# A change to a kernel

A Trainium2 kernel in raw Bass. Each change is traced through the code before it is run; then its result is given, and at the end why.

## The inputs

From the reference program:

~~~python
kernel_name = 'mk_gnn_preln_d1_gnn_r8_f48694'
_drawn_inputs = setup_inputs
def setup_inputs(seed: int=0):
    np.random.seed(seed)
    _w = jnp.asarray
    def _rec_inputs():
        import jax
        import jax.numpy as jnp
        _gk = jax.random.key(seed)
        x = -0.0003713 + 1 * jax.random.normal(jax.random.fold_in(_gk, 1), (12500, 128), jnp.float32)
        src = jax.random.randint(jax.random.fold_in(_gk, 2), (200000,), 0, 12500, jnp.int32)
        dst = jax.random.randint(jax.random.fold_in(_gk, 3), (200000,), 0, 12500, jnp.int32)
        _o = jnp.argsort(dst, stable=True)
        src = src[_o]
        dst = dst[_o]
        edge_attr_48 = -4.21973e-05 + 0.999841 * jax.random.normal(jax.random.fold_in(_gk, 11), (200000, 48), jnp.float32)
        return (x, src, dst, edge_attr_48)
    x, src, dst, edge_attr_48 = _rec_inputs()
    def _L0_gnn_setup():
        import jax, jax.numpy as jnp
        import numpy as np
        N_NODES = 12500
        N_EDGES = 200000
        NODE_DIM = 128
        EDGE_DIM = 48
        HID = 256
        OUT_DIM = 128
        IN_DIM = NODE_DIM + EDGE_DIM
        key = jax.random.key(seed)
        ks = jax.random.split(key, 10)
        def glorot(k, fan_in, fan_out):
            s = (6.0 / (fan_in + fan_out)) ** 0.5
            return jax.random.uniform(k, (fan_in, fan_out), jnp.float32, -s, s)
        return {'x': jax.random.normal(ks[0], (N_NODES, NODE_DIM), jnp.float32), 'edge_attr': jax.random.normal(ks[1], (N_EDGES, EDGE_DIM), jnp.float32), 'edge_index': jax.random.randint(ks[2], (2, N_EDGES), 0, N_NODES, jnp.int64), 'W1': glorot(ks[3], IN_DIM, HID), 'b1': jnp.zeros((HID,), jnp.float32), 'W2': glorot(ks[4], HID, HID), 'b2': jnp.zeros((HID,), jnp.float32), 'W3': glorot(ks[5], HID, OUT_DIM), 'b3': jnp.zeros((OUT_DIM,), jnp.float32)}
    _L0_gnn_all = _L0_gnn_setup()
    _L0_gnn_in = {k: v for k, v in _L0_gnn_all.items() if k in ('W1', 'b1', 'W2', 'b2', 'W3', 'b3')}
    del _L0_gnn_all
    return {'x': x, 'src': src, 'dst': dst, 'edge_attr_48': edge_attr_48, 'L0_gnn_W1': _L0_gnn_in['W1'], 'L0_gnn_b1': _L0_gnn_in['b1'], 'L0_gnn_W2': _L0_gnn_in['W2'], 'L0_gnn_b2': _L0_gnn_in['b2'], 'L0_gnn_W3': _L0_gnn_in['W3'], 'L0_gnn_b3': _L0_gnn_in['b3']}
def setup_inputs(seed=0):
    import zlib
    import numpy as np
    out = dict(_drawn_inputs(seed))
    spreads = {'L0_gnn_b1': (0.0, 0.273), 'L0_gnn_b2': (0.0, 0.1), 'L0_gnn_b3': (0.0, 0.1)}
    factors = {}
    for name, (base, spread) in spreads.items():
        noise = np.random.default_rng([zlib.crc32(name.encode()), seed]).standard_normal(out[name].shape)
        drawn = base * np.exp(spread * noise) if base else spread * noise
        out[name] = jnp.asarray(drawn.astype(out[name].dtype))
    for name, factor in factors.items():
        out[name] = (out[name] * factor).astype(out[name].dtype)
    return out
~~~

## The kernel

This version passes the check below. Parts that the changes do not touch are left out, as marked.

~~~python
from contextlib import ExitStack
import concourse.bass as bass
from concourse import mybir
ALU = mybir.AluOpType
ACT = mybir.ActivationFunctionType
AX = mybir.AxisListType
F32 = mybir.dt.float32
F32R = mybir.dt.float32r
I32 = mybir.dt.int32
def gnn_kernel(nc, x, dst, edge_attr, W1, b1, W2, b2, W3, b3, out):
    N, D = x.shape
    E, ED = edge_attr.shape
    HID = W1.shape[1]
    P = 128
    M = HID // P
    EPS = 1e-5
    PER = 4
    GROUP = P * PER
    NG = -(-E // GROUP)
    TAIL_P = (E - (NG - 1) * GROUP) // PER
    NPG = GROUP * N // E
    GPT = 14
    HALF = GPT // 2
    TILE = NPG * GPT
    TP = TILE // PER
    NT = -(-N // TILE)
    LAST_P = (N - (NT - 1) * TILE) // PER
    BANK = 512
    OVER = BANK - TILE
    WINDOW = 42
    REACH = (WINDOW - 1) / 2
    EARLY = 3
    SLACK = EARLY * NPG
    ROWS = 4
    FULL_ROWS = NG // P
    LAST_G = NG - FULL_ROWS * P
    FAR = float(1 << 20)
# ... lines 38 to 45 stand in the diff
        n = min(HALF, NG - g0)
        return n, min(n, NG - 1 - g0)
    def nodes_p(t):
        return LAST_P if isinstance(t, int) and t == NT - 1 else TP
    with ExitStack() as ctx:
        def sb(name, shape, dt=F32):
            return ctx.enter_context(nc.sbuf_tensor(name, shape, dt))
        def ps(name, shape, dt=F32):
            return ctx.enter_context(nc.psum_tensor(name, shape, dt))
        def sem(name):
            return ctx.enter_context(nc.semaphore(name))
        w1x_hi = sb("w1x_hi", [D, HID], F32R)
        w1x_lo = sb("w1x_lo", [D, HID], F32R)
        w1e_hi = sb("w1e_hi", [ROW2 + ED, HID], F32R)
        w1e_lo = sb("w1e_lo", [ROW2 + ED, HID], F32R)
        w2_hi = sb("w2_hi", [P, M, HID], F32R)
        w2_lo = sb("w2_lo", [P, M, HID], F32R)
        w3 = sb("w3", [P, M, D])
# ... lines 64 to 68 left out
        ident = sb("ident", [P, P])
        one = sb("one", [P, 1])
        window_i = sb("window_i", [P, WINDOW], I32)
        window = sb("window", [P, WINDOW])
        minus_half = sb("minus_half", [P, PER])
        dst_rows = sb("dst_rows", [P, ROWS, GROUP], I32)
# ... lines 75 to 84 stand in the diff
        raw = sb("raw", [P, 4, HALF, PER, ED])
# ... lines 86 to 92 stand in the diff
        stats = sb("stats", [P, PER, 6])
        meanvar = sb("meanvar", [P, 2, PER, 2])
        vareps = sb("vareps", [P, PER])
        rstd = sb("rstd", [P, 2, PER])
        nmr = sb("nmr", [P, 2, PER])
        xn = sb("xn", [P, 2, PER, D])
        resid = sb("resid", [P, 2, PER, D])
# ... lines 100 to 102 left out
        agg_hilo = sb("agg_hilo", [ROW2 + ED, TILE], F32R)
# ... lines 104 to 107 left out
        ones = resid[:, 1, 0, :]
        out_t = sb("out_t", [P, 2, PER, D])
        load_w = out_t[:, :, :, :].rearrange("p k q d -> p (k q d)")
        w2_in = load_w[:, 0:M * HID].rearrange("p (m n) -> p m n", m=M)
        w1x_in = load_w[:, M * HID:(M + 1) * HID]
# ... lines 113 to 121 stand in the diff
        tp = ps("tp", [P, BANK])
# ... lines 123 to 133 stand in the diff
        s_relrow = sem("rel_rows_ready")
        s_relT = sem("rel_transposed")
        s_rel = sem("rel_ready")
# ... lines 137 to 142 left out
        s_carry0 = sem("carry_zeroed")
        s_carry0_act = sem("carry_zeroed_by_act")
# ... lines 145 to 150 stand in the diff
        s_agg_hi = sem("agg_hi_ready")
        s_agg_lo = sem("agg_lo_ready")
        s_w_hi = sem("weights_hi_ready")
        s_w_lo = sem("weights_lo_ready")
        s_carried = sem("overhang_carried")
        s_x = [sem(f"x_loaded{k}") for k in range(2)]
        s_stats = sem("stats_ready")
        s_mv = sem("meanvar_ready")
        s_eps = sem("vareps_ready")
        s_rstd = sem("rstd_ready")
        s_nmr = sem("minus_mean_rstd_ready")
        s_plain = sem("resid_without_b3")
        s_xn = sem("xn_ready")
# ... lines 164 to 177 left out
        def wait(eng, s, count):
            if isinstance(count, int) and count <= 0:
# ... lines 180 to 186 stand in the diff
                    step(i + u, u)
            for i in range(LOOP_END, STEPS):
                step(i, i % 2)
        def where_invalid(eng, engine_type, body):
            eng.wait_ge(s_off, 1)
            _, (flag,) = nc.values_load_multi_w_load_instructions(
                any_invalid[0:1, 0:1], engines=[engine_type], min_val=0, max_val=NG,
                skip_runtime_bounds_check_because="it counts groups")
            with eng.If(flag):
                body()
        def has(i, lag, count):
            return not isinstance(i, int) or 0 <= i - lag < count
        def slot_turn(i, parity):
            return (i - parity) // 2 + 1
# ... lines 201 to 215 stand in the diff
                wait(sp, s_summed, 2 * (i - 2) + half + 1)
                e0 = (i * GPT + half * HALF) * GROUP
                sp.dma_start(raw[:, slot, 0:full].rearrange("p g j d -> p g (j d)"),
                             edge_attr[bass.ds(e0, full * GROUP), :].rearrange(
                                 "(g p j) d -> p g (j d)", p=P, j=PER)).then_inc(s_edges[slot], 16)
                if full < n:
                    sp.dma_start(raw[0:TAIL_P, slot, full].rearrange("p j d -> p (j d)"),
                                 edge_attr[E - TAIL_P * PER:E, :].rearrange(
                                     "(p j) d -> p (j d)", j=PER)).then_inc(s_edges[slot], 16)
            def load_x(t, parity):
                wait(sp, s_plain, t - 1)
                np_ = nodes_p(t)
                of = x[bass.ds(t * TILE, np_ * PER), :].rearrange("(q p) d -> p q d", q=PER)
                for a, b in ([(0, TP)] if np_ == TP else [(0, 96), (96, np_)]):
                    sp.dma_start(x_t[a:b, parity], of[a:b]).then_inc(s_x[parity], 16)
            def store(t, parity):
                sp.wait_ge(s_out, t + 1)
                np_ = nodes_p(t)
# ... lines 234 to 254 stand in the diff
                                 edge_attr[bass.ds(gr * GROUP, rows * PER), :].rearrange(
                                     "(p j) d -> p (j d)", j=PER)).then_inc(s_gen_raw, 16)
                load(0, P)
                with sp.Fori(1, NG - 1) as gr:
                    sp.wait_ge(s_gen_sum, gr * NT)
                    load(gr, P)
                sp.wait_ge(s_gen_sum, (NG - 1) * NT)
                load(NG - 1, TAIL_P)
            where_invalid(sp, mybir.EngineType.SP, general_loads)
# ... lines 264 to 270 stand in the diff
                if has(i, 2, NT):
                    store(i - 2, parity)
# ... lines 273 to 333 stand in the diff
                act.wait_ge(s_nmr, i + 1)
                wait(act, s_tp, i - 1)
                wait(act, s_plain, i - 1)
                for q in range(PER):
                    ln = act.activation(xn[0:np_, parity, q, :], x_t[0:np_, parity, q, :], ACT.Identity,
                                        bias=nmr[0:np_, parity, q:q + 1], scale=rstd[0:np_, parity, q:q + 1])
                ln.then_inc(s_xn, 1)
# ... lines 341 to 357 left out
            def activate1(t):
                n = PER * nodes_p(t)
                for m in range(M):
                    act.wait_ge(s_z1, M * t + m + 1)
                    wait(act, s_h1_lo, M * (t - 1) + m + 1)
# ... lines 363 to 365 left out
                    wait(act, s_z2, M * t)
                    act.activation(h1_hi[:, m, 0:n], h1[:, m, 0:n], ACT.Copy).then_inc(s_h1_hi, 1)
# ... lines 368 to 373 stand in the diff
                if has(i, 1, NT):
                    split_agg(i - 1)
                if has(i, 0, NT):
                    normalize(i, parity)
                if has(i, 2, NT):
# ... lines 379 to 384 stand in the diff
            links = [0]
            def link(*together):
                links[0] += len(together)
# ... lines 388 to 425 stand in the diff
                wait(dve, s_eps, i)
                wait(dve, s_nmr, i - 1)
                for q in range(PER):
                    st = dve.bn_stats(stats[0:np_, q, :], x_t[0:np_, parity, q, :])
                st.then_inc(s_stats, 1)
            def aggregate_stats(i, parity):
                np_ = nodes_p(i)
                for q in range(PER):
                    mv = dve.bn_aggr(meanvar[0:np_, parity, q, :], stats[0:np_, q, :])
                mv.then_inc(s_mv, 1)
                dve.wait_ge(s_mv, i + 1)
                wait(dve, s_rstd, i)
                dve.tensor_scalar(vareps[0:np_, :], meanvar[0:np_, parity, :, 1], EPS, None,
                                  ALU.add).then_inc(s_eps, 1)
            def shift_of_norm(i, parity):
                np_ = nodes_p(i)
                dve.wait_ge(s_rstd, i + 1)
                wait(dve, s_xn, i - 1)
                dve.scalar_tensor_tensor(nmr[0:np_, parity], meanvar[0:np_, parity, :, 0], -1.0,
                                         rstd[0:np_, parity], ALU.mult, ALU.mult).then_inc(s_nmr, 1)
            def onehot_of(i, parity, half):
                n, _ = groups_of(i, half)
                slot = 2 * parity + half
                cols = rel[:, :, :].rearrange("p g j -> p (g j)")[
                    :, bass.ds((i * GPT + half * HALF) * PER, n * PER)]
                return dve.tensor_tensor(onehot[:, slot, 0:n * PER, :],
                                         window[:, :].unsqueeze(1).broadcast_to([P, n * PER, WINDOW]),
                                         cols.unsqueeze(2).broadcast_to([P, n * PER, WINDOW]), ALU.is_equal)
# ... lines 454 to 479 stand in the diff
                def step_of(ins):
                    chain[0] += 1
                    ins.then_inc(s_gen_chain, 1)
                    dve.wait_ge(s_gen_chain, chain[0])
                def turn(rounds, into, shift, sign):
# ... lines 485 to 488 left out
                    dve.wait_ge(s_gen_relT, ROWS * (rounds + 1))
# ... lines 490 to 493 left out
                    step_of(ins)
                dve.wait_ge(s_relT, ROWS)
# ... lines 496 to 509 stand in the diff
                        "p g j -> p (g j)")).then_inc(s_gen_chain, 1)
                    with dve.Fori(0, NT) as n:
                        dve.wait_ge(s_gen_chain, gr * (2 * NT + 1) + 2 * n + 1 + before)
# ... lines 513 to 568 left out
            def add_b3(t, parity):
                np_ = nodes_p(t)
                dve.wait_ge(s_plain, t + 1)
                if isinstance(t, int) and t == 0:
                    dve.wait_ge(s_const, CONSTS)
                dve.tensor_tensor(resid[0:np_, parity], resid[0:np_, parity],
                                  b3r[0:np_, :].unsqueeze(1).broadcast_to([np_, PER, D]),
                                  ALU.add).then_inc(s_resid, 1)
            def finish(t, parity):
                np_ = nodes_p(t)
                dve.wait_ge(s_z3, t + 1)
                dve.wait_ge(s_resid, t + 1)
# ... lines 581 to 594 stand in the diff
                if has(i, 0, NT):
                    load_stats(i, parity)
                if has(i, 1, NT):
                    carry_over(i - 1, 1 - parity)
                if has(i, 0, NT):
                    dve.wait_ge(s_stats, i + 1)
# ... lines 601 to 604 left out
                if has(i, 1, NT):
                    relu_lo(i - 1)
# ... lines 607 to 614 stand in the diff
                    add_x(i - 1, 1 - parity)
# ... lines 616 to 618 left out
                if has(i, 2, NT):
                    finish(i - 2, parity)
# ... lines 621 to 644 stand in the diff
                        pe.wait_ge(s_gen_rows, ROWS * rounds + c + 1)
# ... lines 646 to 650 left out
                def group(gr, rows):
                    with pe.Fori(0, NT) as n:
                        pe.wait_ge(s_gen_raw, (gr + 1) * 16)
                        pe.wait_ge(s_gen_onehot, gr * NT + n + 1)
                        for j in range(PER):
                            mm = pe.matmul(z3[0:ED, :, :].rearrange("p q d -> p (q d)")[:, 0:TILE],
                                           gen_raw[0:rows, j, :], gen_onehot[0:rows, j, :],
                                           start=(j == 0), stop=(j == PER - 1))
                        mm.then_inc(s_gen_sum, 1)
# ... lines 660 to 662 left out
            def offsets_of(i):
                count = sum(groups_of(i, half)[0] for half in range(2))
                _, offsets = nc.values_load_multi_w_load_instructions(
                    offset_row[0:1, bass.ds(i * GPT, count)], engines=[mybir.EngineType.PE],
# ... lines 667 to 686 stand in the diff
                        pe.wait_ge(s_clear, i + 2)
                    for j in range(PER):
                        mm = pe.matmul(banks[0:ED, bass.ds(offsets[k], WINDOW)],
                                       raw[0:rows, slot, k, j, :], onehot[0:rows, slot, k * PER + j, :],
# ... lines 691 to 697 stand in the diff
                wait(pe, s_hT_lo, t)
                for q in range(PER):
                    tr = pe.transpose(tp[:, q * np_:(q + 1) * np_], xn[0:np_, parity, q, :],
                                      ident[0:np_, 0:np_])
                tr.then_inc(s_tp, 1)
            def layer1(t):
                n = PER * nodes_p(t)
                pe.wait_ge(s_hT_lo, t + 1)
                wait(pe, s_h1, M * t)
# ... lines 707 to 712 stand in the diff
                    pe.matmul(z1[:, m, 0:n], w1x_hi[:, cols], hT_hi[:, 0:n], start=True, stop=False)
                    pe.matmul(z1[:, m, 0:n], w1x_lo[:, cols], hT_hi[:, 0:n], start=False, stop=False)
# ... lines 715 to 746 left out
            def step(i, parity):
                if has(i, 1, NT):
                    layer1(i - 1)
                if has(i, -1, NT):
                    offsets = offsets_of(i + 1)
# ... lines 752 to 755 left out
                if has(i, -1, NT):
# ... lines 757 to 763 stand in the diff
    import numpy as _np
# ... lines 765 to 777 left out
~~~

## The check

Each version is built for the chip and then run in the instruction-level simulator with its race detector on. The run must end, and the outputs must be finite and agree with the reference within bounds. A version can fail by a data race, a semaphore race, a deadlock, NaN or inf, wrong values, a read of memory that it has not written, or a refusal by the build. The simulator fills memory that was never written with NaN and refuses most reads of bytes that still belong to an earlier tile.

## Change 1, to the kernel above

~~~diff
--- before.py
+++ after.py
@@ -38,8 +38,10 @@
     ROW2 = 64
     MAGIC = 1.5 * 2.0 ** 23
     assert N * GROUP == NPG * E and E % PER == 0 and N % PER == 0
+    assert (2 * HALF - EARLY) * PER * WINDOW >= PER * TILE
     assert WINDOW <= OVER and FULL_ROWS == ROWS - 1
     LOOP_FIRST, LOOP_END = 4, 24
+    WARM0, WARM1, WARM2 = 10, 6, 4
     STEPS = NT + 2
     def groups_of(i, half):
         g0 = i * GPT + half * HALF if isinstance(i, int) else 0
@@ -75,10 +77,12 @@
         rel_rows = sb("rel_rows", [P, ROWS, GROUP])
         farthest = sb("farthest", [P, ROWS])
         centre_i = sb("centre_i", [P, ROWS], I32)
+        first_i = sb("first_i", [P, ROWS], I32)
         g = {n: sb("g_" + n, [P, ROWS]) for n in (
-            "base", "middle", "centre", "drift", "ok1", "ok2", "ok3", "valid", "invalid",
-            "tile", "tilet", "tile_half", "pair", "parity", "offset", "offset2", "offset3",
-            "at_centre", "instead", "placed", "shift")}
+            "base", "middle", "minus_middle", "centre", "tilet", "tile", "tile_half", "pair", "parity",
+            "begin", "in_tile", "at_centre", "other", "if_before", "if_behind", "from_centre",
+            "drift", "place", "before", "behind", "moved1", "moved2", "moved3", "ok1", "ok2", "ok3",
+            "valid", "invalid", "far", "chosen", "placed", "shift")}
         rel = sb("rel", [P, NG, PER])
         offset_row = sb("offset_row", [1, ROWS * P], I32)
         any_invalid = sb("any_invalid", [1, 1], I32)
@@ -86,7 +90,7 @@
         onehot = sb("onehot", [P, 4, HALF * PER, WINDOW])
         agg_carry = sb("agg_carry", [ED, NT * TILE + OVER])
         POOL_ZEROS = 5 * TILE
-        ACT_ZEROS = (POOL_ZEROS, 16 * TILE, 22 * TILE, NT * TILE + OVER)
+        ACT_ZEROS = (POOL_ZEROS, 10 * TILE, 15 * TILE, 21 * TILE, NT * TILE + OVER)
         gen_onehot = onehot[:, 2:4].rearrange("p s e w -> p (s e w)")[:, 0:PER * TILE].rearrange(
             "p (j n) -> p j n", j=PER)
         x_t = sb("x_t", [P, 2, PER, D])
@@ -113,9 +117,8 @@
         w1e_in = load_w[0:ROW2 + ED, (M + 1) * HID:(M + 2) * HID]
         gen_rel = h[:, :, :].rearrange("p m n -> p (m n)")[:, 0:NG * PER].rearrange(
             "p (g j) -> p g j", j=PER)
-        tables = xn[:, :, :, :].rearrange("p k q d -> p (k q d)")
-        tile_cols = tables[:, 0:TILE]
-        tile_i = tables[:, TILE:2 * TILE].bitcast(I32)
+        tile_cols = xn[:, 1].rearrange("p q d -> p (q d)")[:, 0:TILE]
+        tile_i = resid[:, 1].rearrange("p q d -> p (q d)")[:, 0:TILE].bitcast(I32)
         gen_raw = resid[:, 0].rearrange("p q d -> p (q d)")[:, 0:PER * ED].rearrange("p (j d) -> p j d", j=PER)
         gen_cols = sb("gen_cols", [P, PER])
         agg_ps = ps("agg_ps", [P, 2, BANK])
@@ -123,11 +126,19 @@
         z1 = ps("z1", [P, M, BANK])
         z2 = ps("z2", [P, M, BANK])
         z3 = ps("z3", [P, PER, D])
-        row_banks = (z1[:, 0, :], z1[:, 1, :], z3[:, :, :].rearrange("p q d -> p (q d)"), tp[:, :])
+        row_banks = (z1[:, 0, :], z1[:, 1, :], z2[:, 0, :], z2[:, 1, :])
+        invalid_sum = z2[0:1, 1, 500:502]
+        s_weights = sem("weights_loaded")
         s_const = sem("const_loaded")
+        s_first = sem("first_dst_loaded")
+        s_dst0 = sem("first_dst_rows_loaded")
         s_dst = sem("dst_loaded")
         s_pool_const = sem("pool_const")
+        s_pool_zero = sem("pool_zero")
         s_idx = sem("index_step")
+        s_small0 = sem("first_offsets_placed")
+        s_small0T = sem("first_offsets_transposed")
+        s_off0 = sem("first_offsets_ready")
         s_small = sem("small_ready")
         s_smallT = sem("small_transposed")
         s_off = sem("offsets_ready")
@@ -145,6 +156,7 @@
         s_edges = [sem(f"edges_loaded{k}") for k in range(4)]
         s_onehot = sem("onehot_ready")
         s_summed = sem("half_summed")
+        s_summed_part = sem("part_of_half_summed")
         s_closed = sem("bank_closed")
         s_clear = sem("bank_clear")
         s_agg = sem("agg_ready")
@@ -180,7 +192,7 @@
                 return
             eng.wait_ge(s, count)
         def pipeline(eng, step):
-            for i in range(LOOP_FIRST):
+            for i in range(1, LOOP_FIRST):
                 step(i, i % 2)
             with eng.Fori(LOOP_FIRST, LOOP_END, 2) as i:
                 for u in range(2):
@@ -201,15 +213,9 @@
         @block.sync
         def _(sp):
             rows = dst[0:FULL_ROWS * P * GROUP].rearrange("(c r e) -> r c e", r=P, e=GROUP)
-            sp.dma_start(dst_rows[:, 0:FULL_ROWS, :], rows).then_inc(s_dst, 16)
             d0 = FULL_ROWS * P * GROUP
-            sp.dma_start(dst_rows[0:LAST_G - 1, FULL_ROWS, :],
-                         dst[d0:d0 + (LAST_G - 1) * GROUP].rearrange("(r e) -> r e", e=GROUP)).then_inc(s_dst, 16)
             n = TAIL_P * PER
-            sp.dma_start(dst_rows[LAST_G - 1:LAST_G, FULL_ROWS, 0:n],
-                         dst[E - n:E].rearrange("(r e) -> r e", r=1)).then_inc(s_dst, 16)
-            sp.dma_start(dst_rows[LAST_G - 1:LAST_G, FULL_ROWS, n:GROUP],
-                         dst[E - (GROUP - n):E].rearrange("(r e) -> r e", r=1)).then_inc(s_dst, 16)
+            last_rows = dst[d0:d0 + (LAST_G - 1) * GROUP].rearrange("(r e) -> r e", e=GROUP)
             def load_edges(i, parity, half):
                 n, full = groups_of(i, half)
                 slot = 2 * parity + half
@@ -234,21 +240,34 @@
                 to = out[bass.ds(t * TILE, np_ * PER), :].rearrange("(q p) d -> p q d", q=PER)
                 for a, b in ([(0, TP)] if np_ == TP else [(0, 96), (96, np_)]):
                     sp.dma_start(to[a:b], out_t[a:b, parity]).then_inc(s_stored[parity], 16)
-            sp.wait_ge(s_dst, 64)
-            for half in range(2):
-                load_edges(0, 0, half)
+            sp.dma_start(first_i[:, 0:FULL_ROWS], rows[:, :, 0], allow_slow_non_contiguous=True).then_inc(s_first, 16)
+            sp.dma_start(dst_rows[:, 0, :], rows[:, 0, :]).then_inc(s_dst0, 16)
+            sp.dma_start(first_i[0:LAST_G - 1, FULL_ROWS:ROWS], last_rows[:, 0:1],
+                         allow_slow_non_contiguous=True).then_inc(s_first, 16)
+            sp.dma_start(first_i[LAST_G - 1:LAST_G, FULL_ROWS:ROWS],
+                         dst[E - n:E - n + 1].rearrange("(r e) -> r e", r=1)).then_inc(s_first, 16)
+            load_edges(0, 0, 0)
+            sp.dma_start(dst_rows[:, 1:FULL_ROWS, :], rows[:, 1:FULL_ROWS, :]).then_inc(s_dst, 16)
+            sp.dma_start(dst_rows[0:LAST_G - 1, FULL_ROWS, :], last_rows).then_inc(s_dst, 16)
+            sp.dma_start(dst_rows[LAST_G - 1:LAST_G, FULL_ROWS, 0:n],
+                         dst[E - n:E].rearrange("(r e) -> r e", r=1)).then_inc(s_dst, 16)
+            sp.dma_start(dst_rows[LAST_G - 1:LAST_G, FULL_ROWS, n:GROUP],
+                         dst[E - (GROUP - n):E].rearrange("(r e) -> r e", r=1)).then_inc(s_dst, 16)
+            load_edges(0, 0, 1)
             load_x(0, 0)
-            sp.dma_start(w2_in, W2.rearrange("(m p) n -> p m n", p=P)).then_inc(s_const, 16)
-            sp.dma_start(w1x_in, W1[0:D, :]).then_inc(s_const, 16)
+            load_edges(1, 1, 0)
+            sp.dma_start(w2_in, W2.rearrange("(m p) n -> p m n", p=P)).then_inc(s_weights, 16)
+            sp.dma_start(w1x_in, W1[0:D, :]).then_inc(s_weights, 16)
             for a in (0, ROW2):
-                sp.dma_start(w1e_in[a:a + ED, :], W1[D:D + ED, :]).then_inc(s_const, 16)
-            sp.dma_start(w3[:, :, :], W3.rearrange("(m p) n -> p m n", p=P)).then_inc(s_const, 16)
+                sp.dma_start(w1e_in[a:a + ED, :], W1[D:D + ED, :]).then_inc(s_weights, 16)
+            load_edges(1, 1, 1)
             sp.dma_start(b1c[:, :], b1.rearrange("(m p) -> p m", p=P), allow_slow_non_contiguous=True).then_inc(s_const, 16)
             sp.dma_start(b2c[:, :], b2.rearrange("(m p) -> p m", p=P), allow_slow_non_contiguous=True).then_inc(s_const, 16)
             sp.dma_start(b3r[:, :], b3.rearrange("(r n) -> r n", r=1).broadcast_to([P, D])).then_inc(s_const, 16)
+            sp.dma_start(w3[:, :, :], W3.rearrange("(m p) n -> p m n", p=P)).then_inc(s_const, 16)
+            load_x(1, 1)
             for half in range(2):
-                load_edges(1, 1, half)
-            load_x(1, 1)
+                load_edges(2, 0, half)
             def general_loads():
                 def load(gr, rows):
                     sp.dma_start(gen_raw[0:rows].rearrange("p j d -> p (j d)"),
@@ -264,7 +283,7 @@
             def step(i, parity):
                 if has(i, -2, NT):
                     load_edges(i + 2, parity, 0)
-                if has(i, -1, NT) and not (isinstance(i, int) and i == 0):
+                if has(i, -1, NT):
                     load_x(i + 1, 1 - parity)
                 if has(i, -2, NT):
                     load_edges(i + 2, parity, 1)
@@ -273,61 +292,71 @@
             pipeline(sp, step)
             sp.wait_ge(s_stored[0], 16 * (NT // 2))
             sp.wait_ge(s_stored[1], 16 * (NT // 2 + 1))
-        CONSTS = 16 * 8
+        WEIGHTS, CONSTS = 16 * 4, 16 * 4
         @block.gpsimd
         def _(pool):
-            pool.memset(ones, 1.0).then_inc(s_pool_const, 1)
             pool.iota(window_i[:, :], pattern=[[1, WINDOW]], base=0, channel_multiplier=0).then_inc(s_pool_const, 1)
             pool.iota(centre_i[:, :], pattern=[[NPG * P, ROWS]], base=0,
                       channel_multiplier=NPG).then_inc(s_pool_const, 1)
-            pool.iota(tile_i[:, :], pattern=[[1, TILE]], base=0, channel_multiplier=0).then_inc(s_pool_const, 1)
-            pool.memset(minus_half[:, :], -0.5).then_inc(s_pool_const, 1)
-            pool.memset(one[:, :], 1.0).then_inc(s_pool_const, 1)
-            pool.memset(agg_hilo[:, :].bitcast(F32), 0.0).then_inc(s_pool_const, 1)
-            pool.memset(w1e_hi[:, :].bitcast(F32), 0.0).then_inc(s_pool_const, 1)
-            pool.memset(w1e_lo[:, :].bitcast(F32), 0.0).then_inc(s_pool_const, 1)
             pool.memset(zeros[:, :], 0.0).then_inc(s_pool_const, 1)
-            pool.wait_ge(s_pool_const, 10)
+            pool.memset(ones, 1.0).then_inc(s_pool_const, 1)
+            pool.wait_ge(s_pool_const, 4)
             pool.affine_select(out=ident[:, :], in_=ones, compare_op=ALU.is_equal, fill=0.0, base=0,
                                pattern=[[-1, P]], channel_multiplier=1).then_inc(s_pool_const, 1)
+            pool.memset(one[:, :], 1.0).then_inc(s_pool_const, 1)
+            pool.memset(minus_half[:, :], -0.5).then_inc(s_pool_const, 1)
+            pool.wait_ge(s_pool_const, 5)
+            pool.wait_ge(s_small0, 1)
+            pool.memset(agg_hilo[:, :].bitcast(F32), 0.0).then_inc(s_pool_zero, 1)
+            pool.memset(w1e_hi[:, :].bitcast(F32), 0.0).then_inc(s_pool_zero, 1)
+            pool.memset(w1e_lo[:, :].bitcast(F32), 0.0).then_inc(s_pool_zero, 1)
+            pool.iota(tile_i[:, :], pattern=[[1, TILE]], base=0, channel_multiplier=0).then_inc(s_pool_zero, 1)
             pool.memset(agg_carry[:, 0:POOL_ZEROS], 0.0).then_inc(s_carry0, 1)
+            def rstd_of(i, parity):
+                np_ = nodes_p(i)
+                pool.wait_ge(s_eps, i + 1)
+                wait(pool, s_xn, i - 1)
+                wait(pool, s_nmr, i - 1)
+                pool.tensor_tensor(rstd[0:np_, parity], vareps[0:np_, :], minus_half[0:np_, :],
+                                   ALU.pow).then_inc(s_rstd, 1)
             def step(i, parity):
                 if has(i, 0, NT):
-                    np_ = nodes_p(i)
-                    pool.wait_ge(s_eps, i + 1)
-                    wait(pool, s_xn, i - 1)
-                    wait(pool, s_nmr, i - 1)
-                    pool.tensor_tensor(rstd[0:np_, parity], vareps[0:np_, :], minus_half[0:np_, :],
-                                       ALU.pow).then_inc(s_rstd, 1)
+                    rstd_of(i, parity)
+            pool.wait_ge(s_pool_const, 7)
+            rstd_of(0, 0)
             pipeline(pool, step)
         @block.scalar
         def _(act):
             def clear_bank(k):
                 act.activation(agg_ps[0:ED, k, :], zeros[0:ED, :].broadcast_to([ED, BANK]),
                                ACT.Copy).then_inc(s_clear, 1)
-            act.wait_ge(s_pool_const, 10)
+            act.wait_ge(s_pool_const, 3)
             act.activation(silu_try[:, :], zeros[:, :], ACT.Silu)
             def clear_carry(k):
                 a, b = ACT_ZEROS[k:k + 2]
                 act.activation(agg_carry[:, a:b], zeros[0:ED, :].broadcast_to([ED, b - a]),
                                ACT.Copy).then_inc(s_carry0_act, 1)
-            for k in range(2):
-                clear_bank(k)
-            clear_carry(0)
-            for c in range(ROWS):
+            def rel_of(c):
                 n = P if c < FULL_ROWS else LAST_G
                 act.wait_ge(s_relT, c + 1)
                 act.activation(rel[:, c * P:c * P + n, :],
                                row_banks[c].rearrange("p (j r) -> p r j", j=PER)[:, 0:n, :],
                                ACT.Copy).then_inc(s_rel, 1)
+            for k in range(2):
+                clear_bank(k)
+            clear_carry(0)
+            rel_of(0)
             clear_carry(1)
-            act.wait_ge(s_const, CONSTS)
+            clear_carry(2)
+            for c in range(1, ROWS):
+                rel_of(c)
+            act.wait_ge(s_weights, WEIGHTS)
             act.activation(w2_hi[:, :, :].rearrange("p m n -> p (m n)"), w2_in.rearrange("p m n -> p (m n)"),
                            ACT.Copy).then_inc(s_w_hi, 1)
             act.activation(w1x_hi[:, :], w1x_in, ACT.Copy).then_inc(s_w_hi, 1)
+            act.wait_ge(s_pool_zero, 3)
             for a in (0, ROW2):
                 act.activation(w1e_hi[a:a + ED, :], w1e_in[a:a + ED, :], ACT.Copy).then_inc(s_w_hi, 1)
-            clear_carry(2)
             def normalize(i, parity):
                 np_ = nodes_p(i)
                 act.wait_ge(s_x[parity], 16 * slot_turn(i, parity) + (16 if np_ != TP else 0))
@@ -368,6 +397,8 @@
             def step(i, parity):
                 if has(i, 1, NT):
                     relu(i - 1)
+                if isinstance(i, int) and i == 1:
+                    clear_carry(3)
                 if has(i, 1, NT - 2):
                     act.wait_ge(s_carried, i)
                     clear_bank(1 - parity)
@@ -379,6 +410,7 @@
                     activate2(i - 2)
                 if has(i, 1, NT):
                     activate1(i - 1)
+            normalize(0, 0)
             pipeline(act, step)
         @block.vector
         def _(dve):
@@ -388,38 +420,59 @@
                 for ins in together:
                     ins.then_inc(s_idx, 1)
                 dve.wait_ge(s_idx, links[0])
-            to_tile = (
-                lambda node: dve.tensor_scalar(g["tilet"][:, :], node[:, :], 0.5 - TILE / 2, 1.0 / TILE,
-                                               ALU.add, ALU.mult),
-                lambda: dve.tensor_scalar(g["tile"][:, :], g["tilet"][:, :], MAGIC, -MAGIC, ALU.add, ALU.add),
-                lambda: dve.tensor_scalar(g["tile_half"][:, :], g["tile"][:, :], 0.5, -0.25, ALU.mult, ALU.add),
-                lambda: dve.tensor_scalar(g["pair"][:, :], g["tile_half"][:, :], MAGIC, -MAGIC, ALU.add, ALU.add),
-                lambda: dve.scalar_tensor_tensor(g["parity"][:, :], g["pair"][:, :], -2.0, g["tile"][:, :],
-                                                 ALU.mult, ALU.add),
-                lambda node: dve.scalar_tensor_tensor(g["offset"][:, :], g["tile"][:, :], -float(TILE), node[:, :],
-                                                      ALU.mult, ALU.add),
-                lambda: dve.scalar_tensor_tensor(g["offset2"][:, :], g["parity"][:, :], float(BANK), g["offset"][:, :],
-                                                 ALU.mult, ALU.add))
-            link(*[dve.memset(tile[:, :], 0) for tile in (g["base"], g["middle"], farthest)])
-            dve.wait_ge(s_pool_const, 11)
+            link(*[dve.memset(tile[:, :], 0) for tile in (g["base"], farthest)])
+            dve.wait_ge(s_pool_const, 2)
             link(dve.tensor_scalar(window[:, :], window_i[:, :], -REACH, None, ALU.add),
                  dve.tensor_copy(g["centre"][:, :], centre_i[:, :]))
-            for step_of_tile in to_tile:
-                link(step_of_tile(g["centre"]) if step_of_tile in (to_tile[0], to_tile[5]) else step_of_tile())
-            link(dve.tensor_copy(g["at_centre"][:, :], g["offset2"][:, :]))
-            dve.wait_ge(s_dst, 64)
+            link(dve.tensor_scalar(g["tilet"][:, :], g["centre"][:, :], 0.5 - TILE / 2, 1.0 / TILE,
+                                   ALU.add, ALU.mult))
+            link(dve.tensor_scalar(g["tile"][:, :], g["tilet"][:, :], MAGIC, -MAGIC, ALU.add, ALU.add))
+            link(dve.tensor_scalar(g["tile_half"][:, :], g["tile"][:, :], 0.5, -0.25, ALU.mult, ALU.add),
+                 dve.tensor_scalar(g["begin"][:, :], g["tile"][:, :], float(TILE), None, ALU.mult))
+            link(dve.tensor_scalar(g["pair"][:, :], g["tile_half"][:, :], MAGIC, -MAGIC, ALU.add, ALU.add),
+                 dve.tensor_tensor(g["in_tile"][:, :], g["centre"][:, :], g["begin"][:, :], ALU.subtract))
+            link(dve.scalar_tensor_tensor(g["parity"][:, :], g["pair"][:, :], -2.0, g["tile"][:, :],
+                                          ALU.mult, ALU.add))
+            link(dve.tensor_scalar(g["if_before"][:, :], g["parity"][:, :], -2.0 * BANK, float(BANK + TILE),
+                                   ALU.mult, ALU.add),
+                 dve.tensor_scalar(g["if_behind"][:, :], g["parity"][:, :], -2.0 * BANK, float(BANK - TILE),
+                                   ALU.mult, ALU.add),
+                 dve.scalar_tensor_tensor(g["at_centre"][:, :], g["parity"][:, :], float(BANK), g["in_tile"][:, :],
+                                          ALU.mult, ALU.add))
             row_sets = ((P, slice(0, FULL_ROWS)), (LAST_G, slice(FULL_ROWS, ROWS)))
-            link(*[dve.tensor_copy(g["base"][0:r, c], dst_rows[0:r, c, 0]) for r, c in row_sets])
-            link(dve.tensor_scalar(g["middle"][:, :], g["base"][:, :], REACH, None, ALU.add))
-            for c in range(ROWS):
+            dve.wait_ge(s_first, 48)
+            link(*[dve.tensor_copy(g["base"][0:r, c], first_i[0:r, c]) for r, c in row_sets])
+            link(dve.tensor_scalar(g["middle"][:, :], g["base"][:, :], REACH, None, ALU.add),
+                 dve.tensor_tensor(g["drift"][:, :], g["base"][:, :], g["centre"][:, :], ALU.subtract),
+                 dve.tensor_tensor(g["place"][:, :], g["base"][:, :], g["begin"][:, :], ALU.subtract))
+            def rows_of(c):
                 r = P if c < FULL_ROWS else LAST_G
                 dve.tensor_scalar(rel_rows[0:r, c, :], dst_rows[0:r, c, :], g["middle"][0:r, c:c + 1], None,
                                   ALU.subtract).then_inc(s_relrow, 1)
-            dve.wait_ge(s_relrow, ROWS)
-            for r, c in row_sets:
-                last = dve.tensor_reduce(farthest[0:r, c], rel_rows[0:r, c, :], AX.X, ALU.max,
+            def reduce_of(r, c):
+                return dve.tensor_reduce(farthest[0:r, c], rel_rows[0:r, c, :], AX.X, ALU.max,
                                          apply_absolute_value=True)
-            link(last)
+            dve.wait_ge(s_dst0, 16)
+            link(dve.tensor_scalar(rel_rows[:, 0, :], dst_rows[:, 0, :], g["middle"][:, 0:1], None, ALU.subtract),
+                 dve.scalar_tensor_tensor(g["before"][:, :], g["place"][:, :], 0.0, g["if_before"][:, :],
+                                          ALU.is_lt, ALU.mult),
+                 dve.scalar_tensor_tensor(g["behind"][:, :], g["place"][:, :], float(TILE), g["if_behind"][:, :],
+                                          ALU.is_ge, ALU.mult),
+                 dve.tensor_scalar(g["ok1"][:, :], g["drift"][:, :], -float(SLACK), None, ALU.is_ge))
+            link(reduce_of(P, slice(0, 1)),
+                 dve.tensor_tensor(g["moved2"][:, :], g["drift"][:, :], g["before"][:, :], ALU.add),
+                 dve.scalar_tensor_tensor(g["ok2"][:, :], g["drift"][:, :], float(SLACK), g["ok1"][:, :],
+                                          ALU.is_le, ALU.mult))
+            link(dve.tensor_tensor(g["moved3"][:, :], g["moved2"][:, :], g["behind"][:, :], ALU.add),
+                 dve.scalar_tensor_tensor(g["ok3"][:, :], g["base"][:, :], 0.0, g["ok2"][:, :],
+                                          ALU.is_ge, ALU.mult))
+            link(dve.scalar_tensor_tensor(g["valid"][:, 0:1], farthest[:, 0:1], REACH, g["ok3"][:, 0:1],
+                                          ALU.is_le, ALU.mult))
+            dve.scalar_tensor_tensor(g["placed"][:, 0:1], g["moved3"][:, 0:1], g["valid"][:, 0:1],
+                                     g["at_centre"][:, 0:1], ALU.mult, ALU.add).then_inc(s_small0, 1)
+            link(dve.tensor_scalar(g["far"][:, 0:1], g["valid"][:, 0:1], -FAR, FAR, ALU.mult, ALU.add))
+            dve.tensor_scalar(rel_rows[:, 0, :], rel_rows[:, 0, :], g["far"][:, 0:1], None,
+                              ALU.add).then_inc(s_relrow, 1)
             def load_stats(i, parity):
                 np_ = nodes_p(i)
                 dve.wait_ge(s_x[parity], 16 * slot_turn(i, parity) + (16 if np_ != TP else 0))
@@ -454,26 +507,41 @@
             def make_onehot(i, parity, half):
                 wait(dve, s_summed, 2 * (i - 2) + half + 1)
                 onehot_of(i, parity, half).then_inc(s_onehot, 1)
-            link(dve.tensor_tensor(g["drift"][:, :], g["base"][:, :], g["centre"][:, :], ALU.subtract), to_tile[0](g["base"]))
-            link(dve.tensor_scalar(g["ok1"][:, :], g["drift"][:, :], -float(SLACK), None, ALU.is_ge), to_tile[1]())
-            link(dve.scalar_tensor_tensor(g["ok2"][:, :], g["drift"][:, :], float(SLACK), g["ok1"][:, :],
-                                          ALU.is_le, ALU.mult), to_tile[2]())
-            link(dve.scalar_tensor_tensor(g["ok3"][:, :], g["base"][:, :], 0.0, g["ok2"][:, :],
-                                          ALU.is_ge, ALU.mult), to_tile[3]())
-            link(dve.scalar_tensor_tensor(g["valid"][:, :], farthest[:, :], REACH, g["ok3"][:, :],
-                                          ALU.is_le, ALU.mult), to_tile[4]())
-            link(to_tile[5](g["base"]))
-            link(dve.tensor_scalar(g["invalid"][:, :], g["valid"][:, :], -1.0, 1.0, ALU.mult, ALU.add),
-                 to_tile[6]())
-            link(dve.tensor_tensor(g["instead"][:, :], g["invalid"][:, :], g["at_centre"][:, :], ALU.mult),
-                 dve.tensor_tensor(g["offset3"][:, :], g["offset2"][:, :], g["valid"][:, :], ALU.mult))
-            dve.tensor_tensor(g["placed"][:, :], g["offset3"][:, :], g["instead"][:, :], ALU.add).then_inc(s_small, 1)
+            def weights_lo():
+                dve.wait_ge(s_w_hi, 4)
+                dve.wait_ge(s_pool_zero, 4)
+                for lo, whole, hi in (
+                        (w2_lo[:, :, :].rearrange("p m n -> p (m n)"), w2_in.rearrange("p m n -> p (m n)"),
+                         w2_hi[:, :, :].rearrange("p m n -> p (m n)")),
+                        (w1x_lo[:, :], w1x_in, w1x_hi[:, :]),
+                        (w1e_lo[0:ED, :], w1e_in[0:ED, :], w1e_hi[0:ED, :])):
+                    dve.tensor_tensor(lo, whole, hi.bitcast(F32), ALU.subtract).then_inc(s_w_lo, 1)
+            dve.wait_ge(s_small0T, 1)
+            dve.tensor_copy(offset_row[:, 0:P], z3[0:1, 0, :]).then_inc(s_off0, 1)
             dve.wait_ge(s_rel, 1)
             make_onehot(0, 0, 0)
+            make_onehot(0, 0, 1)
+            dve.wait_ge(s_dst, 64)
+            for c in range(1, ROWS):
+                rows_of(c)
+            make_onehot(1, 1, 0)
+            load_stats(0, 0)
+            dve.wait_ge(s_stats, 1)
+            aggregate_stats(0, 0)
+            make_onehot(1, 1, 1)
+            dve.wait_ge(s_relrow, ROWS)
+            link(reduce_of(P, slice(1, FULL_ROWS)), reduce_of(LAST_G, slice(FULL_ROWS, ROWS)))
+            shift_of_norm(0, 0)
+            link(dve.scalar_tensor_tensor(g["valid"][:, 1:ROWS], farthest[:, 1:ROWS], REACH, g["ok3"][:, 1:ROWS],
+                                          ALU.is_le, ALU.mult))
+            link(dve.tensor_tensor(g["chosen"][:, 1:ROWS], g["moved3"][:, 1:ROWS], g["valid"][:, 1:ROWS], ALU.mult),
+                 dve.tensor_scalar(g["invalid"][:, :], g["valid"][:, :], -1.0, 1.0, ALU.mult, ALU.add))
+            dve.tensor_tensor(g["placed"][:, 1:ROWS], g["chosen"][:, 1:ROWS], g["at_centre"][:, 1:ROWS],
+                              ALU.add).then_inc(s_small, 1)
+            weights_lo()
             dve.wait_ge(s_smallT, 1)
-            dve.tensor_copy(offset_row[:, :], z3[0:1, :, :].rearrange("p q d -> p (q d)"))
-            dve.tensor_reduce(any_invalid[:, :], tp[0:1, 0:2], AX.X, ALU.max).then_inc(s_off, 1)
-            make_onehot(0, 0, 1)
+            dve.tensor_copy(offset_row[:, P:], z3[0:1, 1:ROWS, :].rearrange("p q d -> p (q d)"))
+            dve.tensor_reduce(any_invalid[:, :], invalid_sum, AX.X, ALU.max).then_inc(s_off, 1)
             dve.wait_ge(s_rel, ROWS)
             def general_path():
                 chain = [0]
@@ -496,14 +564,14 @@
                 step_of(dve.tensor_scalar(g["ok1"][:, :], g["valid"][:, :], FAR, None, ALU.mult))
                 step_of(dve.scalar_tensor_tensor(g["shift"][:, :], g["invalid"][:, :], FAR, g["middle"][:, :],
                                                  ALU.mult, ALU.add))
+                dve.wait_ge(s_pool_zero, 4)
                 step_of(dve.tensor_copy(tile_cols, tile_i))
                 dve.wait_ge(s_carry0, 1)
                 dve.wait_ge(s_carry0_act, len(ACT_ZEROS) - 1)
                 turn(0, gen_rel, g["ok1"], ALU.add)
-                dve.wait_ge(s_onehot, 2)
+                dve.wait_ge(s_onehot, 4)
                 turn(1, rel, g["shift"], ALU.subtract)
-                for half in range(2):
-                    step_of(onehot_of(0, 0, half))
+                dve.wait_ge(s_summed_part, 1)
                 before = chain[0]
                 def group(gr):
                     dve.tensor_copy(gen_cols[:, :], gen_rel[:, bass.ds(gr, 1), :].rearrange(
@@ -581,14 +649,6 @@
                 wait(dve, s_stored[parity], 16 * (slot_turn(t, parity) - 1))
                 dve.tensor_tensor(out_t[0:np_, parity], z3[0:np_, :, :], resid[0:np_, parity],
                                   ALU.add).then_inc(s_out, 1)
-            def weights_lo():
-                dve.wait_ge(s_w_hi, 4)
-                for lo, whole, hi in (
-                        (w2_lo[:, :, :].rearrange("p m n -> p (m n)"), w2_in.rearrange("p m n -> p (m n)"),
-                         w2_hi[:, :, :].rearrange("p m n -> p (m n)")),
-                        (w1x_lo[:, :], w1x_in, w1x_hi[:, :]),
-                        (w1e_lo[0:ED, :], w1e_in[0:ED, :], w1e_hi[0:ED, :])):
-                    dve.tensor_tensor(lo, whole, hi.bitcast(F32), ALU.subtract).then_inc(s_w_lo, 1)
             def step(i, parity):
                 if has(i, 2, NT):
                     h1_lo_part(i - 2, 0)
@@ -607,8 +667,6 @@
                     agg_lo(i - 1)
                 if has(i, 0, NT):
                     shift_of_norm(i, parity)
-                if isinstance(i, int) and i == 0:
-                    weights_lo()
                 if has(i, -1, NT):
                     make_onehot(i + 1, 1 - parity, 0)
                 if has(i, 1, NT):
@@ -621,24 +679,27 @@
             pipeline(dve, step)
         @block.tensor
         def _(pe):
-            pe.wait_ge(s_pool_const, 11)
+            pe.wait_ge(s_pool_const, 6)
             n_groups = [P] * FULL_ROWS + [LAST_G]
-            for c, r in enumerate(n_groups):
+            def turn_rows(c):
+                r = n_groups[c]
                 pe.wait_ge(s_relrow, c + 1)
                 for j in range(PER):
                     tr = pe.transpose(row_banks[c][:, j * P:j * P + r],
                                       rel_rows[0:r, c, :].rearrange("r (p j) -> r j p", j=PER)[:, j, :],
                                       ident[0:r, 0:r])
                 tr.then_inc(s_relT, 1)
-            pe.wait_ge(s_small, 1)
-            pe.wait_ge(s_rel, ROWS)
-            for c in range(ROWS):
-                pe.matmul(z3[0:1, c, :], g["placed"][:, c:c + 1], ident[:, :], start=True, stop=True)
-            for c in range(FULL_ROWS):
-                pe.matmul(tp[0:1, 0:1], g["invalid"][:, c:c + 1], one[:, :],
-                          start=(c == 0), stop=(c == FULL_ROWS - 1))
-            pe.matmul(tp[0:1, 1:2], g["invalid"][0:LAST_G, FULL_ROWS:ROWS], one[0:LAST_G, :],
-                      start=True, stop=True, skip_group_check=True).then_inc(s_smallT, 1)
+            for _ in range(WARM0):
+                pe.matmul(tp[:, 0:P], ident[:, :], ident[:, :], start=True, stop=True)
+            pe.wait_ge(s_small0, 1)
+            pe.matmul(z3[0:1, 0, :], g["placed"][:, 0:1], ident[:, :], start=True, stop=True).then_inc(s_small0T, 1)
+            turn_rows(0)
+            for k in range(WARM1):
+                pe.matmul(tp[0:ED, 0:WINDOW], ident[:, 0:ED], ident[:, 0:WINDOW], start=True, stop=True)
+                pe.matmul(tp[ROW2:ROW2 + ED, 0:WINDOW], ident[:, 0:ED], ident[:, 0:WINDOW], start=True, stop=True,
+                          tile_position=(0, ROW2))
+            for k in range(WARM2):
+                pe.matmul(tp[:, 0:P], ident[:, :], ident[:, :], start=True, stop=True)
             def general_path():
                 for rounds in range(2):
                     for c, r in enumerate(n_groups):
@@ -667,20 +728,18 @@
                     min_val=0, max_val=2 * BANK - WINDOW,
                     skip_runtime_bounds_check_because="valid groups lie within SLACK of their tile")
                 return offsets
-            pe.wait_ge(s_off, 1)
-            first_offsets = offsets_of(0)
-            where_invalid(pe, mybir.EngineType.PE, general_path)
             banks = agg_ps[:, :, :].rearrange("p k n -> p (k n)")
             pe.wait_ge(s_clear, 2)
             def sum_tile(i, parity, offsets):
                 sum_groups(i, parity, 0, offsets[0:HALF])
                 sum_groups(i, parity, 1, offsets[HALF:])
-            def sum_groups(i, parity, half, offsets):
+            def sum_groups(i, parity, half, offsets, a=0, b=HALF):
                 n, full = groups_of(i, half)
                 slot = 2 * parity + half
-                pe.wait_ge(s_edges[slot], 16 * slot_turn(i, parity) + (16 if full < n else 0))
-                pe.wait_ge(s_onehot, 2 * i + half + 1)
-                for k in range(n):
+                if a == 0:
+                    pe.wait_ge(s_edges[slot], 16 * slot_turn(i, parity) + (16 if full < n else 0))
+                    pe.wait_ge(s_onehot, 2 * i + half + 1)
+                for k in range(a, min(b, n)):
                     group = half * HALF + k
                     rows = P if k < full else TAIL_P
                     if group == GPT - EARLY and has(i, -1, NT):
@@ -691,7 +750,10 @@
                                        start=False, stop=True, skip_group_check=True)
                     if group == EARLY - 1 and has(i, 1, NT):
                         mm.then_inc(s_closed, 1)
-                mm.then_inc(s_summed, 1)
+                if b < HALF:
+                    mm.then_inc(s_summed_part, 1)
+                else:
+                    mm.then_inc(s_summed, 1)
             def transposes(t, parity):
                 np_ = nodes_p(t)
                 pe.wait_ge(s_xn, t + 1)
@@ -707,6 +769,7 @@
                 if isinstance(t, int) and t == 0:
                     pe.wait_ge(s_w_lo, 3)
                     pe.wait_ge(s_w_hi, 4)
+                    pe.wait_ge(s_weights, WEIGHTS)
                     pe.wait_ge(s_const, CONSTS)
                 for m in range(M):
                     cols = slice(m * P, (m + 1) * P)
@@ -757,7 +820,26 @@
                     sum_tile(i + 1, 1 - parity, offsets)
                 if has(i, 1, NT):
                     layer2(i - 1)
-            sum_tile(0, 0, first_offsets)
+            pe.wait_ge(s_off0, 1)
+            offsets = offsets_of(0)
+            sum_tile(0, 0, offsets)
+            offsets = offsets_of(1)
+            for c in range(1, ROWS):
+                turn_rows(c)
+            sum_groups(1, 1, 0, offsets[0:HALF])
+            sum_groups(1, 1, 1, offsets[HALF:], 0, HALF - EARLY)
+            transposes(0, 0)
+            pe.wait_ge(s_small, 1)
+            for c in range(1, ROWS):
+                pe.matmul(z3[0:1, c, :], g["placed"][:, c:c + 1], ident[:, :], start=True, stop=True)
+            pe.wait_ge(s_rel, ROWS)
+            for c in range(FULL_ROWS):
+                pe.matmul(invalid_sum[:, 0:1], g["invalid"][:, c:c + 1], one[:, :],
+                          start=(c == 0), stop=(c == FULL_ROWS - 1))
+            pe.matmul(invalid_sum[:, 1:2], g["invalid"][0:LAST_G, FULL_ROWS:ROWS], one[0:LAST_G, :],
+                      start=True, stop=True, skip_group_check=True).then_inc(s_smallT, 1)
+            where_invalid(pe, mybir.EngineType.PE, general_path)
+            sum_groups(1, 1, 1, offsets[HALF:], HALF - EARLY, HALF)
             pipeline(pe, step)
 _INS = ["x", "dst", "edge_attr_48", "L0_gnn_W1", "L0_gnn_b1", "L0_gnn_W2", "L0_gnn_b2", "L0_gnn_W3", "L0_gnn_b3"]
 def kernel(**inputs):
~~~

### Trace

1. Hunks in order.
   - Constants: an assertion, WARM0/1/2, `first_i`, new `g` tables, ACT_ZEROS with four ranges.
   - `tile_cols`/`tile_i` move to `xn[:,1]`/`resid[:,1]`; `row_banks` 2 and 3 move to z2; `invalid_sum` is z2 bank 1, columns 500:502; eight new semaphores.
   - `pipeline` starts at 1.
   - SP: the dst load is split over s_first, s_dst0 and s_dst; loads are reordered.
   - Pool: constants are reordered, with s_pool_zero and rstd_of(0).
   - ACT: rel_of, clear_carry order, s_weights, normalize(0,0).
   - DVE: new placement arithmetic, row 0 first, weights_lo and tile 0/1 work before the pipeline.
   - PE: warm matmuls, early offsets, sum_groups in parts.

2. Sizes: NG=391, TAIL_P=80, NPG=32, TILE=448, NT=28, LAST_G=7. The assertion gives 11·4·42=1848 ≥ 1792. The new tables are a few hundred bytes per partition. PSUM stays at agg 2, tp 1, z1 2, z2 2, z3 1: eight banks.

3. SP counts. s_first has three DMAs, and DVE waits for 48. s_dst0 has one, waited at 16. s_dst has four, waited at 64. s_weights has four (w2, w1x, two w1e)=64. s_const has b1, b2, b3, w3=64=CONSTS. All are totals, so no partial DMA count is trusted. The last group starts at E-320=199680, which `dst[E - n:E - n + 1]` reads. The Trainium skill's DMA page says only the full increment means the data landed; each wait asks for exactly that.

4. Does SP block too early? `load_edges(2, 0, half)` waits s_summed 1 and 2, which tile 0 gives. Everything tile 0 and tile 1 need, including weights, consts and x(1), is issued before it. Step 1 then loads edges 3 (s_summed 3, 4) and x(2) (s_plain 1). Old step 0's loads are all in the preamble.

5. Pool: s_pool_const runs window_i 1, centre_i 2, zeros 3, ones 4, ident 5, one 6, minus_half 7. DVE waits 2, ACT 3, PE 6 (ident and one), rstd_of(0) 7: each covers what is read. `tile_i` overlaps `ones` in resid[:,1]. Can the iota overwrite `ones` while affine_select reads it? `pool.wait_ge(s_pool_const, 5)` stands between, so it cannot. DVE's later resid write at tile 1 follows its s_pool_zero 4 wait in weights_lo.

6. Zeroed weights: ACT waits s_pool_zero 3 before writing w1e_hi; DVE waits 4 before w1e_lo. agg_hilo is pool_zero 1, so later ACT and DVE writes are after it.

7. Placement. at_centre = parity·512 + centre−begin; adding drift gives parity·512 + place. For place<0 the right offset is place+448+(1−parity)·512, a difference of 960−1024·parity, which is if_before. For place≥448 it is 64−1024·parity, which is if_behind. `moved3*valid + at_centre` therefore equals the offset. The sorted draw deviates by about 14 nodes at one sigma against SLACK 96, and 512 edges span about 32 nodes against 42, so every group should be valid and the general path should be skipped.

8. DVE chain: every `g` operand of each `link` comes from an earlier link. Partitions 7..127 of row 3 hold base 0, so placed there is at_centre, finite. `rel_rows[:, 0, :]` gains far=−FAR+FAR=0 for a valid group. Tiles 0 and 1 use groups 0–27, inside row 0, and offsets 0–27, inside offset_row[0:128].

9. PSUM banks. Row 0 uses z1 bank 0, row 1 z1 bank 1, rows 2 and 3 the z2 banks. ACT reads each after s_relT c+1 while PE writes the next bank. Does `invalid_sum` overwrite row 3? Row 3 uses columns j·128..j·128+6, the last being 384–390; and PE waits s_rel ROWS first. A first matmul there clears bits, not data, as the PSUM page of the Trainium skill states; the accumulation over c finishes before the second group starts. z3 row 0 is read by DVE, s_off0 follows, and PE waits it before z3 rows 1–3. Layer 2 reaches z2 only after PE's s_off wait in where_invalid, so DVE's read is finished.

10. tp: the warm matmuls write tp only; outputs at partitions 0–47 and 64–111 are column tiles, and `tile_position=(0, ROW2)` agrees with the start partition. K is 128 in both, so there are no differing row tiles. transposes(0,0) overwrites all 448 columns before relu(0) reads, and no other engine reads tp meanwhile.

11. Deadlock. PE: sum_tile(0) needs s_off0 and onehots 1 and 2, which need s_small0T and s_rel 1, all early. Then turn_rows 1–3 need s_relrow 4, given by rows_of after s_dst. ACT rel_of 1–3 follow, then s_w_hi 4, then normalize(0,0), which needs s_nmr 1. DVE gives that in shift_of_norm(0,0), before weights_lo waits s_w_hi. PE's transposes get s_xn 1, s_small was given before weights_lo, s_smallT leads to s_off. No cycle.

12. The split of tile 1. `sum_groups(1, 1, 1, offsets[HALF:], 0, HALF - EARLY)` sums k=0..3 and gives s_summed_part. The second part starts at group 11 and waits s_clear 3. That comes from ACT step 1 after s_carried 1, from DVE carry_over(0), which needs s_closed 1, posted by tile 1's group 2 already. ACT's relu(0) needs s_tp 1, posted by transposes(0,0). s_summed then runs 1, 2, 3, 4, as load_edges(3) and make_onehot expect. The carry waits inside carry_over are left out; even four ACT clears would be met, as clear_carry(3) precedes clear_bank in ACT step 1.

13. Old step 0 per engine: Pool rstd, ACT normalize, DVE stats, norm, weights and onehots of tile 1, PE offsets, sums and transposes. All reappear in the preambles. s_onehot reaches 4 before step 1 makes number 5. A middle step keeps its numbering, and the last tile has 13 groups: half 1 has n=6 with `min(b, n)`=6.

14. Invalid path, if taken: gen_onehot spans columns 0–1791 of slots 2–3, and the unread groups start at 1848; s_summed_part covers the rest. tile_cols in xn[:,1] precedes normalize(1), which needs a later s_nmr.

15. Weighing: no fault was found. The riskiest new access is `invalid_sum` inside row 3's bank, closed by `pe.wait_ge(s_rel, ROWS)` with the where_invalid wait on s_off. What remains is in left-out lines such as carry_over's waits. The forecast is a pass.

Verdict before the run: it passes the check (chance of passing: 83 in 100).

### Result

The version passed the check. It also gave the right result on a Trainium2 chip.

## Why change 1 passed

A near version deadlocked:

~~~text
DeadlockException: Deadlock detected!
simulate(): machine quiescent with 12 timeline(s) still parked — deadlock:
  Core 0: PE waits for ACT, ACT waits for PE.
  The program has branches, so an instruction said to be still to come may never run.
  Core 0: PE is stuck at I-3658 (FusedRegOps, just before kernel.py:745): bank_clear (Sem132) is 2 and must be >= 3. ACT I-360 (Activation, kernel.py:329) would add 1, but comes 2 instructions after I-357, where ACT is stuck; 7 more instructions would add to it.
[cut]
~~~

From that version to this one (the hunks that bear on the fault; 4 others are left out):

~~~diff
--- before.py
+++ after.py
@@ -732,10 +734,11 @@
                 sum_groups(i, parity, 0, offsets[0:HALF])
                 sum_groups(i, parity, 1, offsets[HALF:])
-            def sum_groups(i, parity, half, offsets):
+            def sum_groups(i, parity, half, offsets, a=0, b=HALF):
                 n, full = groups_of(i, half)
                 slot = 2 * parity + half
-                pe.wait_ge(s_edges[slot], 16 * slot_turn(i, parity) + (16 if full < n else 0))
-                pe.wait_ge(s_onehot, 2 * i + half + 1)
-                for k in range(n):
+                if a == 0:
+                    pe.wait_ge(s_edges[slot], 16 * slot_turn(i, parity) + (16 if full < n else 0))
+                    pe.wait_ge(s_onehot, 2 * i + half + 1)
+                for k in range(a, min(b, n)):
                     group = half * HALF + k
                     rows = P if k < full else TAIL_P
@@ -821,5 +827,6 @@
             for c in range(1, ROWS):
                 turn_rows(c)
-            sum_tile(1, 1, offsets)
+            sum_groups(1, 1, 0, offsets[0:HALF])
+            sum_groups(1, 1, 1, offsets[HALF:], 0, HALF - EARLY)
             transposes(0, 0)
             pe.wait_ge(s_small, 1)
@@ -833,4 +840,5 @@
                       start=True, stop=True, skip_group_check=True).then_inc(s_smallT, 1)
             where_invalid(pe, mybir.EngineType.PE, general_path)
+            sum_groups(1, 1, 1, offsets[HALF:], HALF - EARLY, HALF)
             pipeline(pe, step)
 _INS = ["x", "dst", "edge_attr_48", "L0_gnn_W1", "L0_gnn_b1", "L0_gnn_W2", "L0_gnn_b2", "L0_gnn_W3", "L0_gnn_b3"]
~~~

The fragile place is tile 1's summation, now in PE's preamble. Group `GPT - EARLY` = 11 (k=4 of half 1) waits for `s_clear` 3. The third clear is `clear_bank` in ACT's step 1, behind `relu(0)`, which needs the transposed tile 0.

In this version the first part, `sum_groups(1, 1, 1, offsets[HALF:], 0, HALF - EARLY)`, stops after k=3, group 10. `transposes(0, 0)` follows, so ACT can pass `relu(0)`, wait for `s_carried` and clear. Only after `where_invalid` does `sum_groups(1, 1, 1, offsets[HALF:], HALF - EARLY, HALF)` ask for the third clear. `s_closed` 1 was already given at group 2.

The near version had `sum_tile(1, 1, offsets)` before `transposes(0, 0)`. Its message shows `bank_clear` at 2 where 3 is needed, and ACT stuck two instructions before the clear, in a cycle with PE. ACT likely sat at `relu(0)`, waiting for the transposes queued behind PE's own wait; the message printed does not name ACT's semaphore.

The rule comes from the code: PE must issue what ACT's clear depends on before waiting for that clear. In the older kernel, tile 1 was summed in step 0 of the pipeline; that step's order around the transposes is partly left out.

The trace in hindsight. The forecast was right. Step 12 decided it: it places the `s_clear` 3 wait at group 11, after `transposes(0,0)`, and follows ACT's `relu(0)`, the carry and the clear back to PE. That is the cycle the near version ran into. Step 12's "ACT's relu(0) needs s_tp 1" and its account of `carry_over(0)` rest on left-out lines; ACT's position in the near run makes the first likely. The pass settles step 12's doubt about the carry waits for the tested inputs. Step 14's invalid path stays not run if, as step 7 expects, every group is valid. Step 15 ranks `invalid_sum` as riskiest, while the near run shows the split of tile 1 was the tighter spot.

To carry over. When work of a pipeline step is hoisted into a preamble, find each wait inside it for another engine, and follow that engine's queue back to check that nothing it needs first is issued later on the waiting engine.
